# A change to a kernel

A Trainium2 kernel in raw Bass. Each change is traced through the code before it is run; then its result is given, and at the end why.

## The inputs

The reference program's inputs, by name, type and shape:

~~~text
x: float32 [32, 128, 128]
cond_64: float32 [32, 64]
mask_BxS_bf1: bool [32, 128]
L0_cond_wt: float32 [8, 128]
L0_cond_wg: float32 [8, 64]
L0_cond_w_gate: float32 [8, 128, 64]
L0_cond_w_up: float32 [8, 128, 64]
L0_cond_w_down: float32 [8, 64, 128]
L0_cond_sw_gate: float32 [128, 128]
L0_cond_sw_up: float32 [128, 128]
L0_cond_sw_down: float32 [128, 128]
L0_attn_W_qkv: float32 [128, 384]
L0_attn_b_qkv: float32 [384]
L0_attn_ln_w: float32 [128]
L0_attn_ln_b: float32 [128]
L0_cond2_g_norm: float32 [128]
L0_cond2_Wq: float32 [128, 1024]
L0_cond2_Wkv: float32 [128, 128]
L0_cond2_q_scale: float32 [64]
L0_cond2_k_scale: float32 [64]
L0_cond2_null_attn_bias: float32 [16]
L0_cond2_w0: float32 [1, 128]
L0_cond2_b0: float32 [128]
L0_cond2_g0: float32 [128]
L0_cond2_w1: float32 [128, 128]
L0_cond2_b1: float32 [128]
L0_cond2_g1: float32 [128]
L0_cond2_w2: float32 [128, 16]
L0_cond2_b2: float32 [16]
L0_cond2_Wout: float32 [1024, 128]
L0_cond2_g_out: float32 [128]
L0_ffn_w1_w: float32 [512, 128]
L0_ffn_w1_s: float32 [512]
L0_ffn_w2_w: float32 [512, 128]
L0_ffn_w2_s: float32 [512]
L0_ffn_h1_w: float32 [512, 512]
L0_ffn_h1_s: float32 [512]
L0_ffn_h2_w: float32 [512, 512]
L0_ffn_h2_s: float32 [512]
L0_ffn_w3_w: float32 [128, 512]
L0_ffn_w3_s: float32 [128]
~~~

## The kernel

This version passes the check below. Parts that the changes do not touch are left out, as marked.

~~~python
import concourse.bass as bass
from concourse import mybir
from contextlib import ExitStack
B, S, D = 32, 128, 128
GB = 4
NG = B // GB
GT = GB * S
E, EM = 8, 64
NC_ = E * EM // 128
NX = NC_ + 1
HEADS, DH = 16, 64
NP = HEADS // 2
NK = S + 1
HID = 512
# ... lines 15 to 51 stand in the diff
    items = []
    for item in text.split():
        step, ks = item.split(".")
        first, *last = ks.split("-")
        items += [(step, k) for k in range(int(first), int(last[0] if last else first) + 1)]
    return items
ORDER = {engine: parsed(text) for engine, text in ORDER.items()}
# ... lines 59 to 69 stand in the diff
def uses(step, k):
    if step == "qs":
# ... lines 72 to 81 stand in the diff
                bank = (ring, turn[ring] % BANKS[ring])
                turn[ring] += 1
                if STAGE[step] not in active:
                    continue
                here[step, k, n] = (bank, last.get(bank), it)
# ... lines 87 to 90 left out
def layer_kernel(nc, a, out):
    fp32, f32r, u8 = mybir.dt.float32, mybir.dt.float32r, mybir.dt.uint8
    ALU, ACT, AX = mybir.AluOpType, mybir.ActivationFunctionType, mybir.AxisListType.X
    ctx = ExitStack()
    with ctx:
        def sb(name, shape, dt=fp32):
            return ctx.enter_context(nc.sbuf_tensor("sb_" + name, shape, dt))
        def sem(name):
            return ctx.enter_context(nc.semaphore("s_" + name))
        class Signal:
            def __init__(self, name, per_group):
                self.sem, self.per = sem(name), per_group
            def at(self, g, n):
                return max(g * self.per + n, 0)
        xg, xh, xl = sb("xg", [128, GT]), sb("xh", [128, GT], f32r), sb("xl", [128, GT], f32r)
        xs = sb("xs", [128, GB, D])
        x1 = sb("x1", [128, 3, GB, D])
        wgu = [sb("wgu" + n, [128, 2, NX * 128], f32r) for n in "hl"]
# ... lines 109 to 113 left out
        wt, wgT, condT = sb("wt", [128, E]), sb("wgT", [64, E]), sb("condT", [64, B])
# ... lines 115 to 124 left out
        mask = sb("mask", [128, GB, S], u8)
        ident = sb("ident", [128, 128])
        band = sb("band", [128, 128])
        heads2 = sb("heads2", [128, 64])
        ssT = sb("ssT", [128, S])
        ones = sb("ones", [64, 128])
# ... lines 131 to 140 stand in the diff
        maskn = sb("maskn", [128, GB, S])
        gs = sb("gs", [128, 2, GT])
        hT = sb("hT", [128, NX, GT])
        yT, xnT = ([sb(name + n, [128, GT], f32r) for n in "hl"] for name in ("yT", "xnT"))
        qT, kT = hT[:, 0], hT[:, 1]
# ... lines 146 to 149 left out
        kv, n1 = (hT[:, n].rearrange("p (b d) -> p b d", b=GB) for n in (3, 4))
# ... lines 151 to 155 left out
        qs = sb("qs", [128, NP, GT])
        vs = sb("vs", [128, GB, DH])
# ... lines 158 to 160 left out
        sm = sb("sm", [128, HEADS, NK])
        nmx, den, rden = sb("nmx", [128, HEADS]), sb("den", [128, HEADS]), sb("rden", [128, HEADS])
        pT, oT = sb("pT", [128, HEADS, S]), sb("oT", [128, NP, S])
# ... lines 164 to 173 stand in the diff
               "wkv2": res[:].rearrange("p b d -> p (b d)")[:, 0:2 * DH], "w12": al[:].rearrange("p n t -> p (n t)")}
# ... lines 175 to 180 stand in the diff
        pst = sb("pst", [128, 6])
        pmv = sb("pmv", [128, 2])
        prs = sb("prs", [128, 2])
        nkr = sb("nkr", [128, 3])
        banks = {(r, i): ctx.enter_context(nc.psum_tensor(f"ps_{r}{i}", [128, 512], fp32))
# ... lines 186 to 204 stand in the diff
        leaked = Signal("leaked", NX)
        upped = Signal("upped", NC_)
        hidden = Signal("hidden", NX)
        parts_high, parts_low = {n: sem("high_" + n) for n in parts}, {n: sem("low_" + n) for n in parts}
        y_low, xn_low, z_low = Signal("y_low", 1), Signal("xn_low", 1), Signal("z_low", 1)
# ... lines 210 to 224 left out
        mask_row, bias_ready = Signal("mask_row", 1), Signal("bias_ready", 4 * GB)
# ... lines 226 to 236 left out
        l4_psum, scaled, out_ready = Signal("l4_psum", 1), Signal("scaled", 1), Signal("out_ready", 1)
        stored = sem("stored")
        DRAINED = {}
# ... lines 240 to 246 stand in the diff
        DRAINED |= {("q", c, 0): (q_copied, c + 1) for c in range(NP)}
        DRAINED |= {("sim", p // 2, p % 2): (biased, p + 1) for p in range(GB * NP)}
        DRAINED |= {("PT", n, 0): (pt_copied, n + 1) for n in range(4 * GB)}
        DRAINED |= {("PV", n, 0): (ot_copied, n + 1) for n in range(2 * GB)}
# ... lines 251 to 253 left out
        def bank(it, step, k, n=0):
            return banks[PLAN[it][step, k, n][0]]
        def drained_before(it, step, k, n=0):
# ... lines 257 to 259 left out
            signal, count = DRAINED[before[:3]]
            return signal, (SHIFT[STAGE[before[0]]] - before[3]) * signal.per + count
        def iterations(order, steps):
            def body(it):
# ... lines 264 to 270 stand in the diff
        def _(sp):
            def fetch(name, dst, src=None):
                sp.dma_start(dst, a[name] if src is None else src).then_inc(load[name], 16)
            sp.dma_start(xg[:], a["xT"][:, 0:GT]).then_inc(x_loaded.sem, 16)
            fetch("wt", wt[:])
# ... lines 276 to 279 left out
            fetch("cols", cols[:])
            fetch("rows", rows[:], bass.AP(tensor=a["rows"].tensor, offset=0, ap=[[0, 128], [1, NROW]]))
            fetch("pw1", pw1[:])
            fetch("pw2", pw2[:])
            fetch("pb2", pb2[:])
# ... lines 285 to 290 stand in the diff
                .then_inc(mask_loaded.sem, 16)
            sp.wait_ge(pa, 5)
            sp.dma_start(toeplitz, prev).then_inc(s_toep, 16)
            sp.wait_ge(s_toep, 16)
            sp.dma_start(turned_bias, bass.AP(tensor=toeplitz.tensor, offset=0,
                                        ap=[[1, 128], [2 * S, HEADS], [1, S]])).then_inc(s_toepl, 16)
            fetch("wout", wout[:])
            fetch("w12", raw["w12"])
# ... lines 299 to 323 stand in the diff
            pool.memset(ident[:], 0.0)
            pool.memset(band[:], 1.0 / 64.0)
            pool.memset(sel_raw, 0.0)
            pool.memset(ones[:], 1.0)
# ... lines 328 to 331 left out
            pool.iota(pi[:], [[0, 1]], base=S - 1, channel_multiplier=-1).then_inc(const, 1)
            pool.wait_ge(const, 1)
# ... lines 334 to 341 left out
            pool.tensor_copy(pos[:], pi[:]).then_inc(const, 1)
            pool.wait_ge(const, 2)
            pool.affine_select(sel_4d, sel_4d,
                               [[-2, NC_], [-1, 2], [0, EM]], ALU.not_equal, 1.0, base=-E, channel_multiplier=1)
            pool.affine_select(band[:], band[:], [[-1, 128]], ALU.is_ge, 0.0, base=SPAN - 1, channel_multiplier=1)\
                .then_inc(const, 1)
            def power(out_, var, base, add, gate):
                pool.wait_ge(pd, gate)
                pool.tensor_scalar(prs[:, 0:1], var, add, 1.0, ALU.add, ALU.mult).then_inc(pg, 1)
# ... lines 351 to 354 left out
            def null_norm(it, g, k):
                pool.wait_ge(pd, 14)
                pool.tensor_tensor(nkr[:, 2:3], nkr[:, 1:2], mhalf[:, 0:1], ALU.pow).then_inc(pg, 1)
            def null_bias(it, g, k):
                pool.wait_ge(load["rows"], 16)
                pool.tensor_copy(biasm[:, :, 0], nbias).then_inc(pg, 1)
            def rsqrt(which, ln, n):
                def part(it, g, k):
# ... lines 363 to 369 left out
            ln1, ln2, ln3 = (rsqrt(w, s, n) for w, s, n in ((0, "x", 1), (1, "x", 2), (2, "z", 1)))
            def add_lnb(it, g, k):
                pool.wait_ge(xs_loaded.sem, xs_loaded.at(g, 16))
# ... lines 373 to 381 left out
            def bias(it, g, j):
                heads = slice(j % 4 * 4, j % 4 * 4 + 4)
                pool.wait_ge(mask_row.sem, mask_row.at(g, 1))
# ... lines 385 to 390 left out
            def p_norm(it, g, j):
                heads = slice(j % 4 * 4, j % 4 * 4 + 4)
                pool.wait_ge(rden_ready.sem, rden_ready.at(g, j + 1))
                pool.tensor_tensor(sm[:, heads, 1:NK], sm[:, heads, 1:NK],
                                   rden[:, heads].unsqueeze(2).broadcast_to([128, 4, S]), ALU.mult)\
                    .then_inc(p_normed.sem, 1)
            iterations(ORDER["pool"], {"xb": add_lnb, "ln1": ln1, "ln2": ln2, "kv": k_norm, "qn": q_norm,
                                             "pn": p_norm, "bias": bias,
# ... lines 399 to 410 stand in the diff
                    act.activation(ph[1], ph[0], ACT.Silu).then_inc(pa, 1)
                elif k in (1, 3):
                    act.wait_ge(pp, k)
                    act.activation(ph[2], banks["S", 0][:, 0:128], ACT.Copy).then_inc(pa, 1)
                else:
                    act.wait_ge(pp, 4)
                    act.wait_ge(load["pb2"], 16)
                    act.activation(prev[:, 0:S], banks["S", 1][0:HEADS, 0:S], ACT.Identity, bias=pb2[:]).then_inc(pa, 1)
            def bias_copy(it, g, n):
                act.wait_ge(flipped, n + 1)
                act.activation(bias0[:, 4 * n:4 * n + 4].rearrange("p h s -> p (h s)"),
                               banks["ST"[n // 2], n % 2][:], ACT.Copy).then_inc(bias0_ready, 1)
            def part_high(it, g, k):
                name = PARTS[k]
                act.wait_ge(load[name], 16)
                act.activation(parts[name][0][:], raw[name], ACT.Copy).then_inc(parts_high[name], 1)
            def expert(it, g, c):
# ... lines 428 to 430 left out
                act.activation(gs[:, c % 2], bank(it, "exp", c, 0)[:], ACT.Copy).then_inc(gate_copied.sem, 1)
            def x_split(it, g, k):
                act.wait_ge(x_loaded.sem, x_loaded.at(g, 16))
                act.wait_ge(expert_psum.sem, expert_psum.at(g, 0))
                act.activation(xh[:], xg[:], ACT.Copy).then_inc(x_high.sem, 1)
            def rw_copy(it, g, k):
                act.wait_ge(rw_psum.sem, rw_psum.at(g, 1))
                act.wait_ge(expert_psum.sem, expert_psum.at(g, 0))
                act.activation(wT[0:2 * E], bank(it, "rw", 0)[0:2 * E], ACT.Copy).then_inc(rw_turned.sem, 1)
            def y_copy(it, g, k):
                act.wait_ge(y_psum.sem, y_psum.at(g, 1))
                act.wait_ge(qkv_psum.sem, qkv_psum.at(g, 0))
                act.activation(yT[0][:], bank(it, "down", 0)[:], ACT.Copy).then_inc(y_copied.sem, 1)
            def qk(it, g, k):
                for n, (dst, b) in enumerate(((qT, bq), (kT, bk))):
                    act.wait_ge(qkv_psum.sem, qkv_psum.at(g, n + 1))
                    act.wait_ge(scores_psum.sem, scores_psum.at(g, 0))
                    act.activation(dst, bank(it, "qkv", 0, n)[:], ACT.Identity, bias=b).then_inc(qk_copied.sem, 1)
# ... lines 449 to 452 left out
                act.activation(xnT[0][:], bank(it, "xnT", 0)[:], ACT.Copy, scale=gnorm).then_inc(xn_copied.sem, 1)
# ... lines 454 to 457 left out
            def kT_copy(it, g, k):
                act.wait_ge(kT_psum.sem, kT_psum.at(g, 1))
                act.wait_ge(sim_psum.sem, sim_psum.at(g, 0))
                src = bank(it, "kT", 0)[:].rearrange("p (b s) -> p b s", b=GB)
                act.activation(k2[:, :, 1:NK], src, ACT.Copy, scale=ksc).then_inc(kT_copied.sem, 1)
            def exp(it, g, j):
# ... lines 464 to 473 left out
            def ot_copy(it, g, n):
# ... lines 475 to 477 left out
                act.activation(oT[:, pairs].rearrange("p c s -> p (c s)"), bank(it, "PV", n)[:],
                               ACT.Identity, bias=nval).then_inc(ot_copied.sem, 1)
            def zT_copy(it, g, k):
                act.wait_ge(zT_psum.sem, zT_psum.at(g, 1))
                act.wait_ge(l1_psum.sem, l1_psum.at(g, 0))
                act.activation(zT[0][:], bank(it, "zT", 0)[:], ACT.Copy, scale=gout).then_inc(zT_copied.sem, 1)
# ... lines 484 to 488 left out
            def gelu2(it, g, o):
                act.wait_ge(l2_psum.sem, l2_psum.at(g, o + 1))
                act.wait_ge(l3_psum.sem, l3_psum.at(g, 0))
                act.activation(hB[:, o], bank(it, "l2", o)[:], ACT.Gelu, scale=h1s[:, o:o + 1]).then_inc(l2_ready.sem, 1)
            def gelu3(it, g, o):
                act.wait_ge(l3_psum.sem, l3_psum.at(g, o + 1))
                act.wait_ge(l2_psum.sem, l2_psum.at(g, NO))
                act.activation(hA[:, o], bank(it, "l3", o)[:], ACT.Gelu, scale=h2s[:, o:o + 1]).then_inc(l3_ready.sem, 1)
            act.wait_ge(load["cols"], 16)
            iterations(ORDER["act"], {"xh": x_split, "rw": rw_copy, "exp": expert, "down": y_copy, "qkv": qk,
# ... lines 499 to 512 stand in the diff
                return t.unsqueeze(2).broadcast_to([128, t.shape[1], E])
            dve.memset(heads2[:, 0:30], 0.0)
            dve.memset(heads2[:, 32:64], 0.0)
# ... lines 516 to 532 stand in the diff
                    dve.wait_ge(const, 3)
                    link(dve.scalar_tensor_tensor(ph[3], pw0, pos[:], pb0, ALU.mult, ALU.add))
                elif k == 2:
                    dve.wait_ge(pp, 2)
                    link(dve.tensor_tensor(ph[3], banks["S", 1][:, 0:128], pb1, ALU.add))
# ... lines 538 to 544 left out
            def null_key(it, g, k):
                if k == 0:
                    link(dve.tensor_tensor(nks, nkey_r, nkey_r, ALU.mult))
                    link(dve.tensor_reduce(nkr[:, 0:1], nks, AX, ALU.add))
                    dve.wait_ge(load["cols"], 16)
                    link(dve.tensor_scalar(nkr[:, 1:2], nkr[:, 0:1], 1e-24, None, ALU.max))
                    link(dve.tensor_copy(nkr[:, 0:1], nkey))
                else:
                    dve.wait_ge(pg, 5)
# ... lines 554 to 600 stand in the diff
                dve.tensor_tensor(parts[name][1][:], raw[name], parts[name][0][:].bitcast(fp32), ALU.subtract)\
                    .then_inc(parts_low[name], 1)
            own_k, own_z = Signal("own_k", 2), Signal("own_z", 1)
            def row4(r):
                return r.unsqueeze(1).broadcast_to([128, GB, D])
            def low(dst, src, high, scale, signal):
                if scale is None:
                    dve.tensor_tensor(dst, src, high.bitcast(fp32), ALU.subtract).then_inc(signal.sem, 1)
# ... lines 609 to 624 left out
            def expert(it, g, c):
# ... lines 626 to 634 left out
                if c < NC_:
                    dve.tensor_tensor(gs[:, c % 2], bank(it, "exp", c, 1)[:], gs[:, c % 2], ALU.mult)\
# ... lines 637 to 639 left out
                    dve.tensor_tensor(hT[:, c], bank(it, "exp", c, 2)[:], gs[:, c % 2], ALU.mult)\
                        .then_inc(hidden.sem, 1)
# ... lines 642 to 648 stand in the diff
            def values(it, g, k):
                dve.wait_ge(qkv_psum.sem, qkv_psum.at(g, 3))
                dve.wait_ge(mix_psum.sem, mix_psum.at(g, 0))
                dve.tensor_tensor(v1, bank(it, "qkv", 0, 2)[:].rearrange("p (b d) -> p b d", b=GB), row4(bv), ALU.add)\
                    .then_inc(v_ready.sem, 1)
            def banding(it, g, k):
                dve.wait_ge(scores_psum.sem, scores_psum.at(g, 1))
                dve.wait_ge(mix_psum.sem, mix_psum.at(g, 0))
                dve.tensor_tensor(st, bank(it, "scores", 0)[:].rearrange("p (b s) -> p b s", b=GB),
                                  band[:].unsqueeze(1).broadcast_to([128, GB, S]), ALU.mult).then_inc(banded.sem, 1)
# ... lines 659 to 672 left out
            def mix_stats(it, g, k):
                dve.wait_ge(mix_psum.sem, mix_psum.at(g, 1))
                stats(bank(it, "mix", 0)[:].rearrange("p (b d) -> p b d", b=GB), 0, own_x, g, 0, ln_var["x"])
            def ln_1(it, g, k):
# ... lines 677 to 681 left out
                dve.tensor_tensor(n1, n1, row4(lnw), ALU.mult).then_inc(own_x.sem, 1)
                dve.wait_ge(own_x.sem, own_x.at(g, 2))
                dve.wait_ge(xb_ready.sem, xb_ready.at(g, 1))
                dve.wait_ge(x1_in_b.sem, x1_in_b.at(g - 1, 1))
                dve.tensor_tensor(x1[:, 0], n1, xs[:], ALU.add).then_inc(own_x.sem, 1)
                dve.wait_ge(own_x.sem, own_x.at(g, 3))
                stats(x1[:, 0], 1, own_x, g, 3, ln_var["x"])
            def ln_2(it, g, k):
# ... lines 690 to 702 left out
                dve.tensor_copy(kv.rearrange("p b d -> p (b d)"), bank(it, "kv", 0)[:]).then_inc(kv_copied.sem, 1)
# ... lines 704 to 732 left out
                dve.tensor_scalar(ssT[:], bank(it, "qs", 0)[:, 0:S], 1.0 / SCALE ** 2, 1e-24 / SCALE ** 2,
                                  ALU.mult, ALU.max).then_inc(ssq_scaled.sem, 1)
# ... lines 735 to 749 left out
                        ins = dve.scalar_tensor_tensor(sm[:, h], bank(it, "sim", j, odd)[:, m * NK:(m + 1) * NK],
                                                       rq[:, k * HEADS + h:k * HEADS + h + 1], biasm[:, h],
                                                       ALU.mult, ALU.add)
                    ins.then_inc(biased.sem, 1)
            def maxima(it, g, j):
                heads = slice(j % 4 * 4, j % 4 * 4 + 4)
                dve.wait_ge(biased.sem, biased.at(g, 2 * j + 2))
                dve.tensor_reduce(nmx[:, heads], sm[:, heads], AX, ALU.max, negate=True).then_inc(max_ready.sem, 1)
            def sums_inverse(it, g, j):
                heads = slice(j % 4 * 4, j % 4 * 4 + 4)
                dve.wait_ge(exps.sem, exps.at(g, j + 1))
                dve.reciprocal(rden[:, heads], den[:, heads]).then_inc(rden_ready.sem, 1)
# ... lines 762 to 770 left out
            def gated(it, g, o):
# ... lines 772 to 774 left out
                dve.scalar_tensor_tensor(hA[:, o], bank(it, "l1", o, 1)[:], w2s[:, o:o + 1], al[:, o % 2],
                                         ALU.mult, ALU.mult).then_inc(l1_ready.sem, 1)
            def result(it, g, k):
                dve.wait_ge(l4_psum.sem, l4_psum.at(g, 1))
                dve.wait_ge(stored, g * 16)
                dve.tensor_tensor(res[:], bank(it, "l4", 0)[:].rearrange("p (b d) -> p b d", b=GB), row4(w3s), ALU.mult)\
                    .then_inc(scaled.sem, 1)
                dve.wait_ge(scaled.sem, scaled.at(g, 1))
# ... lines 783 to 809 stand in the diff
                if k % 2 == 0:
                    pe.transpose(banks["S", 0][:, 0:128], ph[1], ident[:]).then_inc(pp, 1)
                elif k == 1:
                    pe.wait_ge(load["pw1"], 16)
                    pe.matmul(banks["S", 1][:, 0:128], ph[2], pw1[:], start=True, stop=True).then_inc(pp, 1)
                else:
                    pe.wait_ge(load["pw2"], 16)
                    pe.matmul(banks["S", 1][0:HEADS, 0:S], pw2[:], ph[2], start=True, stop=True).then_inc(pp, 1)
# ... lines 818 to 825 left out
            def free(it, step, k, n=0, *data):
                events = {signal: SHIFT[STAGE[step]] * signal.per + count for signal, count in data}
                drained = drained_before(it, step, k, n)
                if drained is not None:
                    signal, count = drained
                    events[signal] = max(count, events.get(signal, count))
                for signal, count in events.items():
                    pe.wait_ge(signal.sem, signal.at(it, count))
                return bank(it, step, k, n)
            waited = set()
            def weights(*names):
                for n in names:
                    if n not in waited:
                        waited.add(n)
                        pe.wait_ge(*((parts_low[n], 1) if n in parts else (load[n], 16)))
            def expert(it, g, c):
                cut = slice(c * 128, (c + 1) * 128)
                if (g, c) == (0, 0):
                    pe.wait_ge(w_low, 2)
                for n in range(2):
                    three(free(it, "exp", c, n, (x_low, 1))[:], [w[:, n, cut] for w in wgu], (xh[:], xl[:]))\
                        .then_inc(expert_psum.sem, 1)
                if c < NC_:
# ... lines 849 to 857 stand in the diff
                ps = free(it, "down", 0, 0, (hidden, 1))
                for c in range(NX):
# ... lines 860 to 863 left out
            def qkv(it, g, k):
# ... lines 865 to 868 left out
                ps = free(it, "qkv", 0, 2)
# ... lines 870 to 873 left out
            def scores(it, g, k):
                ps = free(it, "scores", 0, 0, (qk_copied, 2))
# ... lines 876 to 879 left out
            def mix(it, g, k):
                ps = free(it, "mix", 0, 0, (v_ready, 1), (banded, 1))
# ... lines 882 to 884 left out
            def turn(it, step, src, ready, g, signal):
                ps = free(it, step, 0, 0, (ready, 1))
# ... lines 887 to 891 left out
            def kv_proj(it, g, k):
                weights("wkv2")
                ps = free(it, "kv", 0, 0, (xn_low, 1))
# ... lines 895 to 901 left out
            def q_sum(it, g, c):
                if (g, c) == (0, 0):
                    pe.wait_ge(bias0_ready, 4)
                ps = free(it, "qs", 0) if c == 0 else bank(it, "qs", 0)
# ... lines 906 to 913 left out
                pe.transpose(bank(it, "qs", 0)[:, S:2 * S], ssT[:], ident[:]).then_inc(ssq_turned.sem, 1)
            def k_turn(it, g, k):
                turn(it, "kT", lambda b: kd[:, b].rearrange("p n d -> p (n d)"), k_normed, g, kT_psum)
            def sim(it, g, j):
                k = j // 4
                ps = [free(it, "sim", j, odd, (kT_copied, 1), (q_copied, NP)) for odd in range(2)]
# ... lines 920 to 926 left out
            def p_turn(it, g, j):
                ps = free(it, "PT", j, 0, (p_normed, j + 1))
# ... lines 929 to 931 left out
            def pv(it, g, n):
                ps = free(it, "PV", n, 0, (v_shifted, 1), (pt_copied, 2 * n + 2))
# ... lines 934 to 948 left out
            def layer1(it, g, o):
                weights("w12")
                for n in range(2):
                    first = n * HID + o * 128
                    three(free(it, "l1", o, n, (z_low, 1))[:], [w[:, first:first + 128] for w in w12], [z[:] for z in zT])\
                        .then_inc(l1_psum.sem, 1)
            def layer(step, w, src, ready, signal):
                def part(it, g, o):
                    weights("h1", "h2")
                    ps = free(it, step, o, 0, (ready, 1 if o == 0 else NO))
# ... lines 959 to 964 left out
            def layer4(it, g, k):
                weights("w3")
                ps = free(it, "l4", 0, 0, (l3_ready, NO))
# ... lines 968 to 1020 left out
~~~

## The check

Each version is built for the chip and then run in the instruction-level simulator with its race detector on. The run must end, and the outputs must be finite and agree with the reference within bounds. A version can fail by a data race, a semaphore race, a deadlock, NaN or inf, wrong values, a read of memory that it has not written, or a refusal by the build. The simulator fills memory that was never written with NaN and refuses most reads of bytes that still belong to an earlier tile.

## Change 1, to the kernel above

~~~diff
--- before.py
+++ after.py
@@ -15,37 +15,36 @@
 NO = HID // 128
 SPAN = 32
 LN_EPS = 1e-5
-ROUTE_OPS = 24
 BIG = 1e30
 SCALE = 8.0
 ORDER = {
     "pe": """
-        rw.0 sim.0 exp.0 sim.1 exp.1-2 sim.2 exp.3 pb.0 sim.3 exp.4 pb.1 down.0 pb.2-3 PT.0 sim.4 zT.0 PT.1
-        sim.5 qkv.0 fl.0-3 l1.0 PT.2 sim.6 l1.1 PV.0 l1.2-3 l2.0 sim.7 PT.3 scores.0 lg.0 l2.1 PT.4 sim.8 z.0
-        PT.5 l2.2 sim.9 l2.3 mix.0 PV.1 PT.6 sim.10 l3.0 PT.7 sim.11 z.1 PV.2 sim.12 PV.3 PT.8 l3.1 z.2 PT.9
-        sim.13 l3.2-3 z.3 xnT.0 PT.10 sim.14 PV.4 q.0-1 sim.15 PT.11 kv.0 qs.0 l4.0 qs.1 q.2-3 PT.12 q.4 qs.2
-        PV.5 qs.3 q.5 z.4 qs.4 q.6 qs.5 q.7 qs.6 PT.13 qs.7 PT.14 z.5 qst.0 PT.15 kT.0 PV.6-7 z.6-7
+        lg.0 rw.0 sim.0 exp.0 sim.1 exp.1-2 pb.0 sim.2 exp.3 pb.1 sim.3 exp.4 down.0 pb.2-3 PT.0 sim.4 zT.0 PT.1
+        sim.5 qkv.0 l1.0 PT.2 sim.6 l1.1-3 PT.3 l2.0 PV.0 sim.7 scores.0 lg.1-7 l2.1 PT.4 sim.8 z.0 PT.5 l2.2
+        sim.9 PV.1 PT.6 l2.3 mix.0 fl.0-3 sim.10 l3.0 PT.7 sim.11 PV.2 z.1 PV.3 sim.12 PT.8 l3.1-2 z.2 PT.9
+        sim.13 l3.3 xnT.0 PT.10 z.3 sim.14 PV.4 q.0-1 sim.15 PT.11 kv.0 qs.0 l4.0 qs.1 q.2-3 PT.12 q.4 PV.5 qs.2
+        z.4 qs.3-4 q.5-7 qs.5 kT.0 qs.6 PT.13 qs.7 PT.14 z.5 qst.0 PT.15 PV.6-7 z.6-7
     """,
     "act": """
-        xh.0 rw.0 exp.0-2 pb.0 exp.3 pb.1 exp.4 ph.0 ex.0-2 PT.0 down.0 pb.2-4 ph.1-2 zT.0 ex.3 PT.1 qkv.0
-        fl.0-3 ph.3 l1.0-1 PT.2 l1.2-3 ex.4-5 PT.3 PV.0 l2.0-1 PT.4 ex.6 PT.5 ex.7 rx.0 l2.2 PV.1 PT.6 l2.3 ex.8
-        PT.7 ex.9 PV.2 ex.10 l3.0 PV.3 PT.8 l3.1 ex.11 PT.9 l3.2-3 xnT.0 PT.10 ex.12 q.0 PV.4 q.1 ex.13 PT.11
-        q.2 ex.14 q.3 PT.12 ex.15 q.4-7 PV.5 PT.13-15 kT.0 PV.6-7
+        xh.0 wh.0 rx.0 rw.0 exp.0-2 pb.0 exp.3 pb.1 exp.4 ph.0 pb.2 ex.0-2 PT.0 down.0 pb.3-4 ph.1-2 zT.0 ex.3
+        PT.1 qkv.0 rx.1 l1.0 PT.2 l1.1-3 ex.4-5 PT.3 PV.0 l2.0 PT.4 ex.6 l2.1 PT.5 ex.7 PT.6 l2.2 PV.1 l2.3 ex.8
+        PT.7 ex.9 PV.2 ex.10 l3.0 PV.3 PT.8 l3.1 ex.11 PT.9 l3.2-3 xnT.0 fl.0-3 PT.10 ex.12 q.0 PV.4 q.1
+        ex.13-14 PT.11 q.2-3 ex.15 PT.12 q.4-7 PV.5 PT.13-15 kT.0 PV.6-7 ph.3
     """,
     "dve": """
-        xl.0 ln3.0 sim.0 exp.0 pb.0 sim.1 exp.1 pb.1 exp.2 max.0 sim.2 exp.3 max.1-2 inv.0 sim.3 exp.4 pl.0 pb.2
-        zT.0 inv.1 max.3 inv.2 sim.4 down.0 pb.3 nk.0-1 pl.1-2 zl.0 inv.3 sim.5 move1.0 max.4 qkv.0 pl.3 l1.0
-        max.5 l1.1-2 sim.6 l1.3 inv.4 move2.0 max.6 sim.7 inv.5 scores.0 rt.0 max.7 sim.8 rt.1-4 max.8 inv.6
-        sim.9 inv.7 mix.0 max.9 sim.10-11 inv.8 max.10 inv.9 ln1.0 inv.10 sim.12 max.11 ln2.0 sim.13 max.12
-        xnT.0 inv.11 sim.14 max.13 q.0 sim.15 inv.12 max.14 q.1 kv.0 inv.13 max.15 l4.0 inv.14 maskn.0 q.2-3
-        inv.15 kT.0 q.4-7 ssq.0 ssc.0 vs.0
+        cg.0 wl.0 x0.0 rt.0-4 rw.0 xl.0 ln3.0 sim.0 exp.0 pb.0 sim.1 exp.1 pb.1 exp.2 sim.2 max.0 exp.3 pb.2
+        max.1-2 inv.0 exp.4 pl.0 pb.3 nk.0 zT.0 sim.3 inv.1 max.3 inv.2 sim.4 down.0 nk.1 pl.1-2 move1.0 zl.0
+        max.4 inv.3 sim.5 qkv.0 l1.0 max.5 l1.1 sim.6 l1.2-3 inv.4 max.6 sim.7 inv.5 move2.0 max.7 scores.0 rt.5
+        sim.8 max.8 inv.6 sim.9 inv.7 mix.0 max.9 sim.10 max.10 sim.11 inv.8-9 ln1.0 rt.8 rt.6-7 inv.10 sim.12
+        max.11 ln2.0 rt.9 sim.13 inv.11 max.12 xnT.0 sim.14 max.13-14 inv.12 q.0 sim.15 q.1 inv.13 kv.0 max.15
+        l4.0 q.2 maskn.0 inv.14 q.3 kT.0 inv.15 q.4-6 ssq.0 ssc.0 q.7 vs.0 pl.3
     """,
     "pool": """
-        pb.0-1 nk.0 nb.0 zT.0 pn.0 bias.4 pn.1 bias.5 pn.2 bias.6 pn.3 bias.7-10 pn.4 bias.11 pn.5-7 bias.12
-        ln1.0 bias.13 xb.0 pn.8-9 bias.14 ln2.0 pn.10-11 bias.15 pn.12-14 bias+.0 kv.0 pn.15 bias+.1-3 qn.0-3
+        pb.0-1 nk.0 nb.0 zT.0 pn.0 bias.4 pn.1 bias.5 pn.2 bias.6 pn.3 bias.7-10 pn.4-5 bias.11 pn.6-7 xb.0
+        ln1.0 bias.12-14 pn.8-9 ln2.0 pn.10-11 bias.15 pn.12-13 kv.0 pn.14 bias+.0 pn.15 bias+.1-3 qn.0-3
     """,
     "sp": """
-        lx.0 maskn.0 xs.0 l4.0
+        rw.0 maskn.0 l4.0
     """,
 }
 def parsed(text):
@@ -59,11 +58,10 @@
 STAGE = {s: "A" for s in ("rw", "exp", "down", "qkv", "scores", "mix", "xnT", "kv", "q", "qs", "qst", "ssq", "ssc", "qn", "kT",
                           "bias+", "maskn", "xb", "ln1", "ln2", "xh", "xl", "vs")}
 STAGE |= {s: "B" for s in ("bias", "sim", "max", "ex", "inv", "pn", "PT", "PV", "z", "move2")}
-STAGE |= {s: "P" for s in ("pb", "fl", "ph", "nk", "nb", "pl")}
-STAGE |= {s: "R" for s in ("lg", "rx", "rt", "lx", "xs")}
+STAGE |= {s: "P" for s in ("lg", "pb", "fl", "wh", "rx", "ph", "cg", "wl", "x0", "rt", "nk", "nb", "pl")}
 STAGE |= {s: "C" for s in ("ln3", "zT", "zl", "l1", "l2", "l3", "l4", "move1")}
-SHIFT = {"R": 2, "P": 1, "A": 1, "B": 0, "C": -1}
-USES = {"lg": "M", "rw": "M", "exp": "MMM", "down": "M", "qkv": "MMM", "scores": "M", "mix": "M", "xnT": "M",
+SHIFT = {"P": 1, "A": 1, "B": 0, "C": -1}
+USES = {"rw": "M", "exp": "MMM", "down": "M", "qkv": "MMM", "scores": "M", "mix": "M", "xnT": "M",
         "kv": "M", "q": "M", "ssq": "", "kT": "M", "sim": "SS", "PT": "T", "PV": "T", "zT": "M",
         "l1": "MM", "l2": "M", "l3": "M", "l4": "M"}
 BANKS = {"M": 3, "S": 2, "T": 2}
@@ -72,10 +70,10 @@
         return "S" if k == 0 else ""
     return "MM" if (step, k) == ("exp", NX - 1) else USES.get(step, "")
 def stages_of(it):
-    return [s for s in "RABC" if 0 <= it + SHIFT[s] < NG] + ["P"] * (it == -1)
+    return [s for s in "ABC" if 0 <= it + SHIFT[s] < NG] + ["P"] * (it == -1)
 def bank_plan():
     last, plan = {}, {}
-    for it in range(-2, NG + 1):
+    for it in range(-1, NG + 1):
         active, turn, here = stages_of(it), {r: 0 for r in BANKS}, {}
         for step, k in ORDER["pe"]:
             for n, ring in enumerate(uses(step, k)):
@@ -131,10 +129,8 @@
         sel = sb("sel", [128, NC_, 128], f32r)
         eps = sb("eps", [128, GB])
         mhalf = sb("mhalf", [128, 16])
-        rg = sb("rg", [128, (GB - 1) * 2 * E + 128], f32r)
-        rt = [sb(f"rt{n}", [128, GB * E]) for n in range(6)]
-        r1 = sb("r1", [128, 6, GB])
-        cg = sb("cg", [64, B * E])
+        route2 = sb("route2", [128, B, 2, E], f32r)
+        rg = sb("rg", [128, (GB - 1) * 2 * E + 128])
         wT = sb("wT", [128, GT], f32r)
         bias0 = sb("bias0", [128, HEADS, S])
         biasm = sb("biasm", [128, HEADS, NK])
@@ -164,10 +160,15 @@
         n3, zT = sb("n3", [128, GB, D]), [sb("zT" + n, [128, GT], f32r) for n in "hl"]
         al, hA, hB = sb("al", [128, 2, GT]), sb("hA", [128, NO, GT]), sb("hB", [128, NO, GT])
         res = sb("res", [128, GB, D])
+        xT = qs[:].rearrange("p c t -> p (c t)")
+        lgt, *rt = (hA[:, i // 2, i % 2 * 256:(i % 2 + 1) * 256] for i in range(8))
+        route = rt[1]
         ph = [hB[:, 0, 128 * i:128 * i + 128] for i in range(4)]
         nks = hB[:, 1, 0:DH]
         flip = hB[:, 1, 256:384]
         prev = hB[0:HEADS, 2, 0:2 * S]
+        cg = hB[0:64, 3, 0:B * E]
+        r1 = [hB[:, 1, 64 + B * i:64 + B * (i + 1)] for i in range(6)]
         turned_bias = sm[:, :, 0:S]
         wgu_raw = hT[:].rearrange("p c t -> p (c t)")[:, 0:2 * NX * 128].rearrange("p (n m) -> p n m", n=2)
         raw = {"wqkv": n3[:].rearrange("p b d -> p (b d)")[:, 0:3 * D], "wq2": oT[:].rearrange("p c s -> p (c s)"),
@@ -175,6 +176,8 @@
         parts = {"wqkv": wqkv, "wq2": wq2, "wkv2": wkv2, "w12": w12}
         sel_raw = pT[:, 0:4].rearrange("p h s -> p (h s)")
         PARTS = ("wqkv", "wkv2", "wq2", "w12")
+        ROUTE_OPS = 25
+        ROUTE_B = ((0, GB), (GB, B))
         prank = sb("prank", [128, E])
         pos = sb("pos", [128, 1])
         pi = sb("pi", [128, 1], mybir.dt.int32)
@@ -186,19 +189,18 @@
                  for r, n in BANKS.items() for i in range(n)}
         zbank = ctx.enter_context(nc.psum_tensor("ps_z", [128, 512], fp32))
         toeplitz = nc.dram_tensor("toeplitz", (HEADS, 2 * S), fp32, kind="Internal").ap()
-        load = {n: sem("ld_" + n) for n in a if n not in ("x", "xT", "mask")}
+        load = {n: sem("ld_" + n) for n in a if n not in ("x", "mask")}
         mask_loaded = Signal("mask_loaded", 16)
         s_toep, s_toepl = sem("toep_stored"), sem("bias_loaded")
         const = sem("const")
         pa, pd, pp, pg = sem("pro_act"), sem("pro_dve"), sem("pro_pe"), sem("pro_pool")
-        cg_ready = sem("cg_ready")
+        cg_ready, logits, routed, route_exp = sem("cg_ready"), sem("logits"), sem("routed"), sem("route_exp")
         flipped, bias0_ready = sem("flipped"), sem("bias0_ready")
         x_loaded, xs_loaded = Signal("x_loaded", 16), Signal("xs_loaded", 16)
         xb_ready = Signal("xb_ready", 1)
         x1_in_b, x1_in_c = Signal("x1_in_b", 1), Signal("x1_in_c", 1)
         own_x = Signal("own_x", 4)
-        routed, route_exp, logits = Signal("routed", ROUTE_OPS), Signal("route_exp", 1), Signal("logits", 1)
-        rw_psum, rw_turned = Signal("rw_psum", 1), Signal("rw_turned", 1)
+        rw_taken, rw_psum, rw_turned = Signal("rw_taken", 1), Signal("rw_psum", 1), Signal("rw_turned", 1)
         expert_psum = Signal("expert_psum", 3 * NX - 1)
         x_high, x_low, w_high, w_low = Signal("x_high", 1), Signal("x_low", 1), sem("w_high"), sem("w_low")
         gate_copied = Signal("gate_copied", NX)
@@ -240,7 +242,7 @@
         for c in range(NX):
             DRAINED |= {("exp", c, 0): (gate_copied, c + 1), ("exp", c, 2): (hidden, c + 1),
                         ("exp", c, 1): (upped, c + 1) if c < NC_ else (hidden, c + 1)}
-        DRAINED |= {("lg", 0, 0): (routed, 2), ("rw", 0, 0): (rw_turned, 1), ("down", 0, 0): (y_low, 1),
+        DRAINED |= {("rw", 0, 0): (rw_turned, 1), ("down", 0, 0): (y_low, 1),
                     ("qkv", 0, 0): (qk_copied, 1), ("qkv", 0, 1): (qk_copied, 2), ("qkv", 0, 2): (v_ready, 1), ("scores", 0, 0): (banded, 1), ("mix", 0, 0): (mixed, 1),
                     ("xnT", 0, 0): (xn_low, 1), ("kv", 0, 0): (kv_copied, 1), ("qs", 0, 0): (ssq_copied, 1),
                     ("kT", 0, 0): (kT_copied, 1), ("zT", 0, 0): (z_low, 1), ("l4", 0, 0): (scaled, 1)}
@@ -264,7 +266,7 @@
                 for step, k in order:
                     if STAGE[step] in stages_of(it):
                         steps[step](it, it + SHIFT[STAGE[step]], k)
-            for it in range(-2, NG + 1):
+            for it in range(-1, NG + 1):
                 body(it)
         block = ctx.enter_context(nc.Block())
         @block.sync
@@ -285,6 +287,7 @@
             fetch("wd", wd[:])
             fetch("wqkv", raw["wqkv"])
             sp.dma_start(xs[:], a["x"][0:GB].rearrange("b p f -> p b f")).then_inc(xs_loaded.sem, 16)
+            fetch("xT", xT)
             fetch("wkv2", raw["wkv2"])
             fetch("wq2", raw["wq2"])
             sp.dma_start(mask[:].rearrange("p b s -> p (b s)"), a["mask"][0:GT].unsqueeze(0).broadcast_to([128, GT]))\
@@ -299,25 +302,25 @@
             fetch("h1", h1[:])
             fetch("h2", h2[:])
             fetch("w3", w3[:])
-            def load_xT(it, g, k):
-                if g > 0:
-                    sp.wait_ge(x_low.sem, x_low.at(g, 0))
-                    sp.dma_start(xg[:], a["xT"][:, g * GT:(g + 1) * GT]).then_inc(x_loaded.sem, 16)
             def load_x(it, g, k):
-                if g > 0:
-                    sp.wait_ge(own_x.sem, own_x.at(g, 0))
-                    sp.dma_start(xs[:], a["x"][g * GB:(g + 1) * GB].rearrange("b p f -> p b f"))\
-                        .then_inc(xs_loaded.sem, 16)
+                if g == 0:
+                    return
+                sp.wait_ge(x_low.sem, x_low.at(g, 0))
+                sp.dma_start(xg[:], a["xT"][:, g * GT:(g + 1) * GT]).then_inc(x_loaded.sem, 16)
+                sp.wait_ge(own_x.sem, own_x.at(g, 0))
+                sp.dma_start(xs[:], a["x"][g * GB:(g + 1) * GB].rearrange("b p f -> p b f"))\
+                    .then_inc(xs_loaded.sem, 16)
             def load_mask(it, g, k):
-                if g > 0:
-                    sp.wait_ge(mask_row.sem, mask_row.at(g, 0))
-                    sp.dma_start(mask[:].rearrange("p b s -> p (b s)"),
-                                 a["mask"][g * GT:(g + 1) * GT].unsqueeze(0).broadcast_to([128, GT]))\
-                        .then_inc(mask_loaded.sem, 16)
+                if g == 0:
+                    return
+                sp.wait_ge(mask_row.sem, mask_row.at(g, 0))
+                sp.dma_start(mask[:].rearrange("p b s -> p (b s)"),
+                             a["mask"][g * GT:(g + 1) * GT].unsqueeze(0).broadcast_to([128, GT]))\
+                    .then_inc(mask_loaded.sem, 16)
             def store(it, g, k):
                 sp.wait_ge(out_ready.sem, out_ready.at(g, 1))
                 sp.dma_start(out[g * GB:(g + 1) * GB].rearrange("b p f -> p b f"), res[:]).then_inc(stored, 16)
-            iterations(ORDER["sp"], {"lx": load_xT, "xs": load_x, "maskn": load_mask, "l4": store})
+            iterations(ORDER["sp"], {"rw": load_x, "maskn": load_mask, "l4": store})
             sp.wait_ge(stored, 16 * NG)
         @block.gpsimd
         def _(pool):
@@ -399,12 +402,14 @@
                                              "bias+": bias, "zT": ln3, "pb": pos_var, "nk": null_norm, "nb": null_bias})
         @block.scalar
         def _(act):
-            act.wait_ge(load["wg"], 16)
-            act.wait_ge(load["wu"], 16)
-            act.activation(wgu[0][:], wgu_raw, ACT.Copy).then_inc(w_high, 1)
-            def route_exps(it, g, k):
-                act.wait_ge(routed.sem, routed.at(g, 2))
-                act.activation(rt[1][:], rt[0][:], ACT.Exp, scale=0.5).then_inc(route_exp.sem, 1)
+            def experts_high(it, g, k):
+                act.wait_ge(load["wg"], 16)
+                act.wait_ge(load["wu"], 16)
+                act.activation(wgu[0][:], wgu_raw, ACT.Copy).then_inc(w_high, 1)
+            def route_exps(it, g, n):
+                lo, hi = ROUTE_B[n]
+                act.wait_ge(routed, n * ROUTE_OPS + 3)
+                act.activation(rt[1][:, lo * E:hi * E], rt[0][:, lo * E:hi * E], ACT.Exp).then_inc(route_exp, 1)
             def pos_bias(it, g, k):
                 if k in (0, 2):
                     act.wait_ge(pd, (5, 10)[k // 2])
@@ -499,14 +504,14 @@
                                            "xnT": xn, "q": q_tile, "kT": kT_copy,
                              "ex": exp, "PT": pt_copy, "PV": ot_copy, "zT": zT_copy,
                              "l1": silu, "l2": gelu2, "l3": gelu3,
-                             "rx": route_exps, "pb": pos_bias, "fl": bias_copy, "ph": part_high})
+                             "wh": experts_high, "rx": route_exps, "pb": pos_bias, "fl": bias_copy, "ph": part_high})
         @block.vector
         def _(dve):
-            done = [0]
-            def link(ins):
-                done[0] += 1
-                ins.then_inc(pd, 1)
-                dve.wait_ge(pd, done[0])
+            done = {pd: 0, routed: 0}
+            def link(ins, own=pd):
+                done[own] += 1
+                ins.then_inc(own, 1)
+                dve.wait_ge(own, done[own])
             def te(t):
                 return t.rearrange("p (b e) -> p b e", e=E)
             def over(t):
@@ -516,17 +521,22 @@
             for n in range(2):
                 for m in range(2):
                     dve.memset(heads2[64 * m:64 * m + 64, 30 + n:31 + n], float(n == m))
-            dve.memset(rg[:].bitcast(fp32), 0.0)
+            dve.memset(rg[:], 0.0)
             dve.memset(wT[:].bitcast(fp32), 0.0)
-            dve.wait_ge(load["condT"], 16)
-            dve.wait_ge(load["wgT"], 16)
-            dve.tensor_tensor(cg[:].rearrange("p (b e) -> p b e", e=E), condT[:].unsqueeze(2).broadcast_to([64, B, E]),
-                              wgT[:].unsqueeze(1).broadcast_to([64, B, E]), ALU.mult).then_inc(cg_ready, 1)
-            dve.wait_ge(const, 3)
-            dve.tensor_copy(sel[:].rearrange("e c m -> e (c m)"), sel_raw).then_inc(w_low, 1)
-            dve.wait_ge(w_high, 1)
-            dve.tensor_tensor(wgu[1][:], wgu_raw, wgu[0][:].bitcast(fp32), ALU.subtract).then_inc(w_low, 1)
-            dve.wait_ge(w_low, 2)
+            def selectors(it, g, k):
+                dve.wait_ge(load["condT"], 16)
+                dve.wait_ge(load["wgT"], 16)
+                dve.tensor_tensor(cg.rearrange("p (b e) -> p b e", e=E), condT[:].unsqueeze(2).broadcast_to([64, B, E]),
+                                  wgT[:].unsqueeze(1).broadcast_to([64, B, E]), ALU.mult).then_inc(cg_ready, 1)
+                dve.wait_ge(const, 3)
+                dve.tensor_copy(sel[:].rearrange("e c m -> e (c m)"), sel_raw).then_inc(w_low, 1)
+            def experts_low(it, g, k):
+                dve.wait_ge(w_high, 1)
+                dve.tensor_tensor(wgu[1][:], wgu_raw, wgu[0][:].bitcast(fp32), ALU.subtract).then_inc(w_low, 1)
+                dve.wait_ge(w_low, 2)
+            def first_split(it, g, k):
+                dve.wait_ge(x_high.sem, 1)
+                dve.tensor_tensor(xl[:], xg[:], xh[:].bitcast(fp32), ALU.subtract).then_inc(x_low.sem, 1)
             def pos_layer(it, g, k):
                 if k == 0:
                     dve.wait_ge(load["rows"], 16)
@@ -554,47 +564,45 @@
                     for b in range(GB):
                         ins = dve.tensor_scalar(k2[:, b, 0:1], nkr[:, 0:1], nkr[:, 2:3], ksc, ALU.mult, ALU.mult)
                     link(ins)
-            def routing(it, g, part):
-                top1, top2, both, scale, best, share = (r1[:, n] for n in range(6))
-                shifted, weight, score_, hit, first, second = (te(t[:]) for t in rt)
-                rank = prank[:].unsqueeze(1).broadcast_to([128, GB, E])
-                taken = rg[:, 0:GB * 2 * E].rearrange("p (b n e) -> p b n e", b=GB, n=2)
-                count = [(0, 2, 5, 10, 16)[part]]
+            def routing(it, g, k):
+                n, part = k // 5, k % 5
+                lo, hi = ROUTE_B[n]
+                lg, *r = (t[:, lo * E:hi * E] for t in (lgt, *rt))
+                one = [t[:, lo:hi] for t in r1]
+                rank = prank[:].unsqueeze(1).broadcast_to([128, hi - lo, E])
                 def step(ins):
-                    count[0] += 1
-                    ins.then_inc(routed.sem, 1)
-                    dve.wait_ge(routed.sem, routed.at(g, count[0]))
+                    link(ins, routed)
                 def pick(scores, top, onehot):
-                    step(dve.tensor_reduce(top, scores, AX, ALU.max))
-                    step(dve.tensor_tensor(hit, scores, over(top), ALU.is_equal))
-                    step(dve.tensor_tensor(hit, hit, rank, ALU.mult))
-                    step(dve.tensor_reduce(best, hit, AX, ALU.max))
-                    step(dve.tensor_tensor(onehot, rank, over(best), ALU.is_equal))
+                    step(dve.tensor_reduce(top, te(scores), AX, ALU.max))
+                    step(dve.tensor_tensor(te(r[3]), te(scores), over(top), ALU.is_equal))
+                    step(dve.tensor_tensor(te(r[3]), te(r[3]), rank, ALU.mult))
+                    step(dve.tensor_reduce(one[5], te(r[3]), AX, ALU.max))
+                    step(dve.tensor_tensor(te(onehot), rank, over(one[5]), ALU.is_equal))
                 if part == 0:
-                    raw_logits = te(bank(it, "lg", 0)[:, 0:GB * E])
-                    dve.wait_ge(logits.sem, logits.at(g, 1))
-                    step(dve.tensor_reduce(both, raw_logits, AX, ALU.max))
-                    step(dve.tensor_tensor(shifted, raw_logits, over(both), ALU.subtract))
+                    dve.wait_ge(logits, 1 if n == 0 else NG)
+                    step(dve.tensor_scalar(lg, zbank[:, lo * E:hi * E], 0.5, None, ALU.mult))
+                    step(dve.tensor_reduce(one[0], te(lg), AX, ALU.max))
+                    step(dve.tensor_tensor(te(r[0]), te(lg), over(one[0]), ALU.subtract))
                 elif part == 1:
-                    dve.wait_ge(route_exp.sem, route_exp.at(g, 1))
-                    step(dve.tensor_reduce(both, weight, AX, ALU.add))
-                    step(dve.reciprocal(share, both))
-                    step(dve.tensor_tensor(score_, weight, over(share), ALU.mult))
+                    dve.wait_ge(route_exp, n + 1)
+                    step(dve.tensor_reduce(one[1], te(r[1]), AX, ALU.add))
+                    step(dve.reciprocal(one[2], one[1]))
+                    step(dve.tensor_tensor(te(r[2]), te(r[1]), over(one[2]), ALU.mult))
                 elif part == 2:
-                    pick(score_, top1, first)
+                    pick(r[2], one[3], r[4])
                 elif part == 3:
-                    step(dve.scalar_tensor_tensor(shifted, first, -4.0, score_, ALU.mult, ALU.add))
-                    pick(shifted, top2, second)
+                    step(dve.scalar_tensor_tensor(r[5], r[4], -4.0, r[2], ALU.mult, ALU.add))
+                    pick(r[5], one[4], r[6])
                 else:
-                    step(dve.tensor_tensor(both, top1, top2, ALU.add))
-                    step(dve.tensor_scalar(both, both, 1e-20, None, ALU.add))
-                    step(dve.reciprocal(scale, both))
-                    step(dve.tensor_tensor(first, first, second, ALU.add))
-                    step(dve.tensor_tensor(first, first, score_, ALU.mult))
-                    step(dve.tensor_tensor(first, first, over(scale), ALU.mult))
-                    dve.wait_ge(rw_psum.sem, rw_psum.at(g, 0))
-                    step(dve.tensor_copy(taken[:, :, 0], first))
-                    step(dve.tensor_tensor(taken[:, :, 1], first, taken[:, :, 0].bitcast(fp32), ALU.subtract))
+                    step(dve.tensor_tensor(one[0], one[3], one[4], ALU.add))
+                    step(dve.tensor_scalar(one[0], one[0], 1e-20, None, ALU.add))
+                    step(dve.reciprocal(one[1], one[0]))
+                    step(dve.tensor_tensor(r[1], r[4], r[6], ALU.add))
+                    step(dve.tensor_tensor(r[1], r[1], r[2], ALU.mult))
+                    step(dve.tensor_tensor(te(r[1]), te(r[1]), over(one[1]), ALU.mult))
+                    step(dve.tensor_copy(route2[:, lo:hi, 0], te(r[1])))
+                    step(dve.tensor_tensor(route2[:, lo:hi, 1], te(r[1]), route2[:, lo:hi, 0].bitcast(fp32), ALU.subtract))
+                    assert done[routed] == (n + 1) * ROUTE_OPS
             def part_low(it, g, k):
                 name = PARTS[k]
                 dve.wait_ge(parts_high[name], 1)
@@ -642,7 +650,14 @@
                 else:
                     dve.tensor_tensor(hT[:, c], bank(it, "exp", c, 1)[:], gs[:, c % 2], ALU.mult)\
                         .then_inc(hidden.sem, 1)
+            def rw_take(it, g, k):
+                dve.wait_ge(rw_psum.sem, rw_psum.at(g, 0))
+                dve.tensor_copy(rg[:, 0:GB * 2 * E],
+                                route2[:].bitcast(fp32).rearrange("p b n e -> p (b n e)")[:, g * GB * 2 * E:g * GB * 2 * E + GB * 2 * E])\
+                    .then_inc(rw_taken.sem, 1)
             def x_split(it, g, k):
+                if g == 0:
+                    return
                 dve.wait_ge(x_high.sem, x_high.at(g, 1))
                 dve.wait_ge(expert_psum.sem, expert_psum.at(g, 0))
                 dve.tensor_tensor(xl[:], xg[:], xh[:].bitcast(fp32), ALU.subtract).then_inc(x_low.sem, 1)
@@ -783,27 +798,29 @@
                 dve.wait_ge(x1_in_c.sem, x1_in_c.at(g, 1))
                 dve.tensor_tensor(res[:], res[:], x1[:, 2], ALU.add).then_inc(out_ready.sem, 1)
             iterations(ORDER["dve"], {
-                "exp": expert, "qkv": values, "scores": banding, "mix": mix_stats, "ln1": ln_1, "ln2": ln_2,
+                "rw": rw_take, "exp": expert, "qkv": values, "scores": banding, "mix": mix_stats, "ln1": ln_1, "ln2": ln_2,
                 "kv": keys, "kT": keys_normed, "q": q_copy, "ssq": q_sums, "ssc": q_sums_copy, "maskn": mask_scores, "move1": move_to_c,
                 "move2": move_to_b, "sim": score, "max": maxima, "inv": sums_inverse,
                 "xl": x_split, "vs": values_shift, "down": y_split, "xnT": xn_split, "zl": z_split,
                 "ln3": z_stats, "zT": ln_z, "l1": gated, "l4": result,
-                "pb": pos_layer, "nk": null_key, "rt": routing,
+                "cg": selectors, "wl": experts_low, "x0": first_split, "pb": pos_layer, "nk": null_key, "rt": routing,
                 "pl": part_low})
         @block.tensor
         def _(pe):
-            def route_logits(it, g, k):
-                if g == 0:
+            def route_logits(it, g, n):
+                if n == 0:
                     pe.wait_ge(const, 1)
                     pe.wait_ge(cg_ready, 1)
+                    pe.matmul(zbank[:, 0:B * E], ones[:], cg, start=True, stop=True)
                     pe.wait_ge(load["wt"], 16)
-                ps = free(it, "lg", 0)
-                pe.wait_ge(x_loaded.sem, x_loaded.at(g, 16))
-                pe.matmul(ps[:, 0:GB * E], ones[:], cg[:, g * GB * E:(g + 1) * GB * E], start=True, stop=True)
-                for b in range(GB):
-                    ins = pe.matmul(ps[:, b * E:(b + 1) * E], xg[:, b * S:(b + 1) * S], wt[:],
+                    pe.wait_ge(x_loaded.sem, 16)
+                elif n == 1:
+                    pe.wait_ge(load["xT"], 16)
+                src = xg if n == 0 else xT
+                for b in range(n * GB, (n + 1) * GB):
+                    ins = pe.matmul(zbank[:, b * E:(b + 1) * E], src[:, b * S:(b + 1) * S], wt[:],
                                     start=False, stop=True, skip_group_check=True)
-                ins.then_inc(logits.sem, 1)
+                ins.then_inc(logits, 1)
             def pos_bias(it, g, k):
                 pe.wait_ge(const, 3)
                 pe.wait_ge(pa, k + 1)
@@ -849,9 +866,9 @@
                     ps = free(it, "exp", c, 2, (rw_turned, 1))
                     pe.matmul(ps[:], sel[:, c], wT[:], start=True, stop=True).then_inc(expert_psum.sem, 1)
             def rw_turn(it, g, k):
-                ps = free(it, "rw", 0, 0, (routed, ROUTE_OPS))
+                ps = free(it, "rw", 0, 0, (rw_taken, 1))
                 for b in range(GB):
-                    ins = pe.transpose(ps[:, b * S:(b + 1) * S], rg[:, b * 2 * E:b * 2 * E + 128].bitcast(fp32), ident[:])
+                    ins = pe.transpose(ps[:, b * S:(b + 1) * S], rg[:, b * 2 * E:b * 2 * E + 128], ident[:])
                 ins.then_inc(rw_psum.sem, 1)
             def down(it, g, k):
                 weights("wd")
~~~

### Trace

1. The hunks in order.
 - Constants and ORDER: stage R goes. `lg`, `wh`, `rx`, `cg`, `wl`, `x0`, `rt` become prologue stage P. `lg` leaves USES and so the M ring. Iterations start at -1.
 - Buffers: `route2` [128, 32, 2, 8] is new and `rg` becomes fp32. `xT` lies in `qs`, `lgt` and `rt` in `hA`, `cg` and `r1` in `hB`.
 - Semaphores: `logits`, `routed`, `route_exp` become plain. `rw_taken` is new. `load` gains `xT`.
 - sync: one `xT` fetch, and `load_x` merges the xg and xs loads.
 - scalar: `experts_high`, and `route_exps(n)` on two column ranges.
 - vector: `link` takes a semaphore; `selectors`, `experts_low`, `first_split`, `routing` in 10 parts, `rw_take`.
 - tensor: `route_logits` writes `zbank` in 8 parts; `rw_turn` waits on `rw_taken`.

2. Sizes of the aliases. `xT` needs 32*128 = 4096 columns, and `qs` has NP*GT = 8*512 = 4096. `lgt, *rt` are eight 256-column slices of `hA` (4 x 512), and B*E = 256. `r1` takes `hB[:, 1, 64:256]`, between `nks` (0:64) and `flip` (256:384). `cg` is in row 3, `prev` in row 2, `ph` in row 0. No two overlap.

3. Does `qs` get overwritten before the last logits matmul reads `xT`? On PE `lg.1-7` stands before `q.0-1`. The copies into `qs` drain the q banks (`q_copied`), so they follow q's PSUM results. The Trainium skill's tensor-engine page states that matmuls start and complete in program order, so the reads of `xT` are over by then. The matmul side waits `load["xT"], 16`.

4. Start at it = -1, stages A (g = 0) and P. PE `lg.0` waits `const` 1, `cg_ready` 1, `load["wt"]` and `x_loaded` 16, each produced without needing PE. DVE runs `cg.0 wl.0 x0.0`. `wl` waits `w_high`, which ACT's `xh.0 wh.0` supplies after its loads. `x0` waits `x_high` 1. `rt.0` waits `logits` 1, and three steps bring `routed` to 3. ACT `rx.0` waits 0*25+3 = 3 and then sets `route_exp` to 1, and `rt.1` proceeds. No cycle appears here.

5. Count for range 0: part 0 has 3 steps, part 1 has 3, part 2 has 5, part 3 has 1+5 = 6, part 4 has 8. The total is 25 = `ROUTE_OPS`, so the assert in `rt.4` holds.

6. `rw.0` on DVE copies 64 columns of `route2` into `rg` after the `link` waits. PE waits `rw_taken`. `rg` is 3*16+128 = 176 columns and memset, so the last transpose slice 48:176 is written. `rw_psum.at(g, 0)` = g holds the next copy back until group g-1 was transposed.

7. Zbank logits: `pe.matmul(zbank[:, 0:B * E], ones[:], cg, start=True, ...)` sets bits on 256 columns, and later matmuls with `start=False` accumulate. Another user of the bank is the `z` step of stage B, which first runs at it = 0. `lg.1-7` comes in the same -1 pass, and `rt.5` waits `logits` = NG = 8, that is 1 + 7. This closes.

8. Can `rx.1` stall ACT for ever? ACT has it after `qkv.0` and waits `routed` 25+3 = 28. DVE reaches `rt.5` after `scores.0`, which needs ACT's `qkv.0` and earlier entries, `ph.1-2` among them, all ahead of `rx.1`. PE `lg.1-7` follows `scores.0`. `rt.5` yields 26, 27, 28, so `rx.1` goes on and sets `route_exp` to 2.

9. The DVE order for the second range reads `rt.5`, then much later `ln1.0 rt.8 rt.6-7 inv.10`, then `ln2.0 rt.9`. With `n, part = k // 5, k % 5`, k = 8 is n = 1, part 3; k = 6 is part 1; k = 7 is part 2. `parsed` keeps textual order and `iterations` walks `for step, k in order` without sorting. Thus part 3 is issued before parts 1 and 2. Does part 3 need them?

10. Part 3 is `step(dve.scalar_tensor_tensor(r[5], r[4], -4.0, r[2], ALU.mult, ALU.add))`. For n = 1, lo = 4 and hi = 32, so the slices are columns 32:256. `r[2]` there is written by part 1 (`te(r[2])`, `te(r[1])`, `over(one[2])`), and `r[4]` by part 2 (`pick(r[2], one[3], r[4])`). Neither has run at `rt.8`. Each `step` only waits on its own running count, 29 to 34, so it delays nothing until parts 1 and 2.

11. Did anything else write those bytes? `rt.1` and `rt.2` with n = 0 wrote only columns 0:32. `rt[2]` is slice i = 3, `hA[:, 1, 256:512]`, and `rt[4]` is slice i = 5, `hA[:, 2, 256:512]`. The printed writers of `hA` by its own name are `gated` (l1) and `gelu3` (l3), both stage C with SHIFT -1, first active at it = 1. No printed prologue DMA or `raw` view uses `hA`. So at it = -1, `rt.8` reads columns 32:256 of both slices unwritten.

12. What follows? In the simulator unwritten memory holds NaN, so if the read went through, `r[5]` would be NaN and `one[4]` would be taken from it. `rt.6-7` then fill `r[2]`, `one[3]` and `r[4]`, but `rt.9` adds `one[3]` and `one[4]`, so the routing scale for batches 4 to 31 is spoilt. The assert does not catch the order: the total is still 50 after `rt.9`.

13. Remaining places. `load_x` g > 0 waits `x_low.at(g, 0)` = g and `own_x`; the first split raises `x_low` by one for g = 0 and `x_split` skips g = 0, so the counts agree. `own_x` waits precede the new xs load. `hA` is rewritten by C only at it = 1, after `rt.9` on the same DVE stream.

14. Weighing. Semaphore counts close and no cycle is found, so the run should reach `rt.8` in the first pass. There the vector engine reads two `hA` ranges nobody has written, on every schedule, since the order on that queue is fixed. Any NaN downstream would be a consequence of that read. The forecast is a failure by reading unwritten memory, with a NaN report as the nearest alternative.

Verdict before the run: it reads memory that it has not written, or goes out of bounds (chance of passing: 3 in 100).

### Result

The version read memory that it had not written, or went out of bounds.

~~~text
RuntimeError: Attempt to read data for sbuf tensor sb_hA (id: 77) accessed memory that's uninitialized
~~~

## Trying a fix

Steps 9 to 11 found it: the message's `sb_hA` holds `r[2]` and `r[4]`, which `rt.8` reads in columns 32:256 before `rt.6-7` write them. A repair must issue the second range's parts as 5, 6, 7, 8, 9; the ORDER line does that.

~~~diff
--- before.py
+++ after.py
@@ -36,5 +36,5 @@
         max.1-2 inv.0 exp.4 pl.0 pb.3 nk.0 zT.0 sim.3 inv.1 max.3 inv.2 sim.4 down.0 nk.1 pl.1-2 move1.0 zl.0
         max.4 inv.3 sim.5 qkv.0 l1.0 max.5 l1.1 sim.6 l1.2-3 inv.4 max.6 sim.7 inv.5 move2.0 max.7 scores.0 rt.5
-        sim.8 max.8 inv.6 sim.9 inv.7 mix.0 max.9 sim.10 max.10 sim.11 inv.8-9 ln1.0 rt.8 rt.6-7 inv.10 sim.12
+        sim.8 max.8 inv.6 sim.9 inv.7 mix.0 max.9 sim.10 max.10 sim.11 inv.8-9 ln1.0 rt.6-8 inv.10 sim.12
         max.11 ln2.0 rt.9 sim.13 inv.11 max.12 xnT.0 sim.14 max.13-14 inv.12 q.0 sim.15 q.1 inv.13 kv.0 max.15
         l4.0 q.2 maskn.0 inv.14 q.3 kT.0 inv.15 q.4-6 ssq.0 ssc.0 q.7 vs.0 pl.3
~~~

With `rt.6-8`, part 1 waits `route_exp` 2, part 2 writes `r[4]`, and part 3 then reads filled columns. The counts still end at 50, and `rx.1` needs only 28, reached by `rt.5`, so no wait cycle arises. The remaining risk is a second fault behind this one, such as a race on the aliases in `hA`, `hB` or `qs`; the waits, together with the order on each queue, speak against it. Chance of passing: 93 in 100.

The patched version passed the check.

The pass confirms the read before write in the second range and the forecast that no second fault lay behind it in the simulator; the patched version was not run on a chip. The patch cures the fault: parts 1 and 2 now fill their columns before part 3 reads them. It gives up no line of the change beyond the misplaced entry, and adds no wait. The printed ORDER text shows no other swapped part.

## Why change 1 failed

The rule that decides the case: SBUF bytes must be written before they are read, and the simulator refuses a vector instruction's read of bytes never written. A `link` wait counts only steps already issued, so it cannot supply a producer that stands later in the same queue.

Before the change, `rt.0` and then `rt.1-4` kept the parts in ascending order.

By the code a chip would be harmed too (not run): part 3 would derive `one[4]` and `r[6]` from leftover bytes, and `rt.9` uses both for batches 4 to 31.

The trace in hindsight. The forecast was right, by the real cause. Step 9 decided it by decoding the part numbers; steps 10 and 11 found the unwritten columns.

Step 13 is false in one point: "after `rt.9` on the same DVE stream" covers `gated`, but `gelu3`, which step 11 lists as a writer of `hA`, runs on the scalar engine.

The pass of the patched version settles, for the simulator only, the doubts closed in steps 3, 6, 7 and 8 over `xT`, `rg`, `zbank` and `rx.1`. The trace named no second fault beyond the NaN that would follow from this read. The trace named no second fault beyond the NaN that would follow from this read.

To carry over. When a change splits a computation into numbered parts placed in an engine's order list, decode each number to its part and data range, and check that producers precede consumers in every range. A self-count wait and a final count assert do not catch parts swapped ahead of that assert.
